# A change to a kernel

A Trainium2 kernel in Tile. Each change is traced through the code before it is run; then its result is given, and at the end why.

## The kernel

This version passes the check below.

~~~python
from contextlib import ExitStack
import concourse.bass as bass
import concourse.tile as tile
from concourse import mybir
from concourse.bass import ts
from concourse.masks import make_causal_mask, make_identity
from concourse._compat import with_exitstack
F32 = mybir.dt.float32
F32R = mybir.dt.float32r
U8 = mybir.dt.uint8
AF = mybir.ActivationFunctionType
ALU = mybir.AluOpType
AX = mybir.AxisListType
ROTARY_BASE = 10000.0
INFTY_APPROX = 1e30
LN_EPS = 1e-5
@with_exitstack
def kernel_body(
    ctx: ExitStack,
    tc: tile.TileContext,
    x: bass.AP,
    wq: bass.AP,
    wk: bass.AP,
    wv: bass.AP,
    wo: bass.AP,
    k0: bass.AP,
    k1: bass.AP,
    k2: bass.AP,
    s0: bass.AP,
    s1: bass.AP,
    s2: bass.AP,
    cos_t: bass.AP,
    sin_t: bass.AP,
    out: bass.AP,
):
    nc = tc.nc
    P = 128
    B, T, M = x.shape
    H, D = wq.shape[1], wq.shape[2]
    HD = H * D
    F0, F1 = k0.shape[1], k1.shape[1]
    NT = T // P
    NM = M // P
    NF0, NF1 = F0 // P, F1 // P
    VH = 512 // D
    HALF = D // 2
    N_SLOTS = B * H
    wpool = ctx.enter_context(tc.tile_pool(name="weights", bufs=1))
    cpool = ctx.enter_context(tc.tile_pool(name="consts", bufs=1))
    xpool = ctx.enter_context(tc.tile_pool(name="x", bufs=2))
    npool = ctx.enter_context(tc.tile_pool(name="xn", bufs=1))
    hpool = ctx.enter_context(tc.tile_pool(name="ffn", bufs=1))
    work = ctx.enter_context(tc.tile_pool(name="work", bufs=2))
    small = ctx.enter_context(tc.tile_pool(name="small", bufs=8))
    ps_mm = ctx.enter_context(tc.tile_pool(name="ps_mm", bufs=2, space=bass.MemoryType.PSUM))
    ps_s = ctx.enter_context(tc.tile_pool(name="ps_s", bufs=2, space=bass.MemoryType.PSUM))
    ps_t = ctx.enter_context(tc.tile_pool(name="ps_t", bufs=2, space=bass.MemoryType.PSUM))
    ps_y = ctx.enter_context(tc.tile_pool(name="ps_y", bufs=1, space=bass.MemoryType.PSUM))
    def load_x(b):
        t = xpool.tile([P, NT, M], F32, tag="x", name=f"x_{b}")
        nc.sync.dma_start(t, x[b].rearrange("(c p) m -> p c m", p=P))
        return t
    xs = {0: xpool.tile([P, NT, M], F32, tag="x", name="x_0")}
    for c in range(NT):
        (nc.scalar if c % 2 else nc.sync).dma_start(xs[0][:, c, :], x[0, ts(c, P), :])
    wv_sb = wpool.tile([P, NM, HD], F32, tag="wv", name="wv_sb")
    wq_sb = wpool.tile([P, NM, HD], F32, tag="wq", name="wq_sb")
    wk_sb = wpool.tile([P, NM, HD], F32, tag="wk", name="wk_sb")
    def load_w(engine, sb, w, h0, h1):
        engine.dma_start(
            sb[:, :, h0 * D : h1 * D],
            w[:, h0:h1, :].rearrange("(c p) h d -> p c (h d)", p=P),
        )
    cos_sb = cpool.tile([P, T], F32, tag="cos", name="cos_sb")
    sin_sb = cpool.tile([P, T], F32, tag="sin", name="sin_sb")
    s_sb = cpool.tile([P, 3], F32, tag="s", name="s_sb")
    k0_sb = [
        hpool.tile([P, 2, F0], U8, tag="h1h", name=f"k0_{c}", bufs=2) for c in range(NM)
    ]
    k1_sb = work.tile([P, NF0, F1], U8, tag="v", name="k1_sb")
    k2_sb = hpool.tile([P, NF1, M], U8, tag="h1l", name="k2_sb", bufs=2)
    wo_sb = wpool.tile([P, H, M], F32, tag="wo", name="wo_sb")
    load_w(nc.sync, wq_sb, wq, 0, 2)
    load_w(nc.scalar, wk_sb, wk, 0, 2)
    nc.sync.dma_start(cos_sb, cos_t)
    nc.scalar.dma_start(sin_sb, sin_t)
    for i, s in enumerate((s0, s1, s2)):
        nc.scalar.dma_start(s_sb[:, i : i + 1], s.partition_broadcast(P))
    load_w(nc.sync, wv_sb, wv, 0, VH)
    for c in range(NM):
        nc.sync.dma_start(k0_sb[c], k0.rearrange("(i c p) f -> c p i f", p=P, c=NM)[c])
    load_w(nc.sync, wq_sb, wq, 2, H)
    load_w(nc.sync, wk_sb, wk, 2, H)
    nc.sync.dma_start(k1_sb, k1.rearrange("(c p) f -> p c f", p=P))
    load_w(nc.sync, wv_sb, wv, VH, H)
    nc.sync.dma_start(wo_sb, wo.rearrange("h d m -> d h m"))
    nc.sync.dma_start(k2_sb, k2.rearrange("(c p) f -> p c f", p=P))
    ident = cpool.tile([P, P], F32, tag="ident", name="ident")
    make_identity(nc, ident)
    causal = cpool.tile([P, P], F32, tag="causal", name="causal")
    make_causal_mask(nc, causal, mask_val=-INFTY_APPROX)
    half_sb = cpool.tile([P, NT], F32, tag="half", name="half_sb")
    nc.gpsimd.memset(half_sb, -0.5)
    w0_sb = wpool.tile([P, NM, F0], F32R, tag="w0", name="w0_sb")
    w1_sb = wpool.tile([P, NF0, F1], F32R, tag="w1", name="w1_sb")
    w2_sb = wpool.tile([P, NF1, M], F32R, tag="w2", name="w2_sb")
    sg_sb = cpool.tile([P, 3], F32, tag="sg", name="sg_sb")
    sg2_sb = cpool.tile([P, 3], F32, tag="sg2", name="sg2_sb")
    nsg_sb = cpool.tile([P, 3], F32, tag="nsg", name="nsg_sb")
    ab_sb = cpool.tile([P, 3], F32, tag="ab", name="ab_sb")
    c_sb = cpool.tile([P, 1], F32, tag="c", name="c_sb")
    def make_scales():
        neg = small.tile([P, 3], F32, tag="neg", name="neg", bufs=1)
        nc.vector.tensor_scalar(neg, s_sb, 0.0, None, ALU.is_lt)
        nc.vector.tensor_scalar(sg_sb, s_sb, 0.0, None, ALU.is_gt)
        nc.vector.tensor_tensor(sg_sb, sg_sb, neg, ALU.subtract)
        nc.vector.tensor_scalar(sg2_sb, sg_sb, 2.0, None, ALU.mult)
        nc.vector.tensor_scalar(nsg_sb, sg_sb, -1.0, None, ALU.mult)
        nc.vector.tensor_tensor(ab_sb, s_sb, sg_sb, ALU.mult)
        nc.vector.tensor_scalar(c_sb, ab_sb[:, 0:1], ab_sb[:, 1:2], 8.0, ALU.mult, ALU.mult)
        nc.vector.tensor_tensor(c_sb, c_sb, ab_sb[:, 2:3], ALU.mult)
    def make_w0():
        for c in range(NM):
            kb = hpool.tile([P, F0], F32, tag="h0h", name=f"kb_{c}")
            nc.vector.tensor_scalar(kb, k0_sb[c][:, 1, :], sg_sb[:, 0:1], None, ALU.mult)
            nc.vector.scalar_tensor_tensor(
                w0_sb[:, c, :], k0_sb[c][:, 0, :], sg_sb[:, 0:1], kb, ALU.mult, ALU.subtract
            )
    def make_w1(reduced, raised):
        for c in range(NF0):
            if c % 2:
                behind(nc.scalar.activation(
                    w1_sb[:, c, :], k1_sb[:, c, :], AF.Identity,
                    bias=nsg_sb[:, 1:2], scale=sg2_sb[:, 1:2],
                ), raised)
            else:
                behind(nc.vector.tensor_scalar(
                    w1_sb[:, c, :], k1_sb[:, c, :], sg2_sb[:, 1:2], sg_sb[:, 1:2],
                    ALU.mult, ALU.subtract,
                ), reduced)
    def make_w2(reduced):
        behind(nc.vector.tensor_scalar(
            w2_sb, k2_sb, sg2_sb[:, 2:3], sg_sb[:, 2:3], ALU.mult, ALU.subtract
        ), reduced)
    def behind(instruction, after):
        if after is not None:
            tc.add_manual_dep(instruction.ins, after.ins.name, mybir.DependencyInfo(
                mybir.DependencyClass.NoSync, mybir.DependencyReason.DATA
            ), reason="in its slot")
    xns, xnTs, halves = {}, {}, {}
    def layernorm(b, after=None):
        xt = xs[b]
        st = small.tile([P, NT, nc.vector.BN_STATS_DIM], F32, tag="st", name=f"st_{b}", bufs=2)
        mv = small.tile([P, NT, nc.vector.BN_AGGR_DIM], F32, tag="mv", name=f"mv_{b}", bufs=2)
        for c in range(NT):
            begun = nc.vector.bn_stats(st[:, c, :], xt[:, c, :])
            behind(begun, after)
            nc.vector.bn_aggr(mv[:, c, :], st[:, c, :])
        rs = small.tile([P, NT], F32, tag="rs", name=f"rs_{b}", bufs=2)
        nc.gpsimd.tensor_scalar(rs, mv[:, :, 1], LN_EPS, None, ALU.add)
        raised = nc.gpsimd.tensor_tensor(rs, rs, half_sb, ALU.pow)
        xn = npool.tile([P, NT, M], F32, tag="xn", name=f"xn_{b}")
        for c in range(NT):
            nc.vector.tensor_scalar(
                xn[:, c, :], xt[:, c, :], mv[:, c, 0:1], rs[:, c : c + 1],
                ALU.subtract, ALU.mult,
            )
        xns[b] = xn
        return raised
    def transpose_xn(b):
        xn = xns.pop(b)
        xnT = npool.tile([P, NM, T], F32, tag="xnT", name=f"xnT_{b}")
        xh = npool.tile([P, NM, T], F32R, tag="xh", name=f"xh_{b}")
        xl = npool.tile([P, NM, T], F32R, tag="xl", name=f"xl_{b}")
        xnTs[b], halves[b] = xnT, (xh, xl)
        ready = []
        for m in range(NM):
            pt = ps_t.tile([P, T], F32, tag="t", name=f"pxn_{b}_{m}")
            for c in range(NT):
                nc.tensor.transpose(pt[:, ts(c, P)], xn[:, c, ts(m, P)], ident)
            nc.vector.tensor_copy(xnT[:, m, :], pt)
            if b == 0 and m == NM - 1:
                make_scales()
            ready.append(pt)
            if b or m:
                for n, pt in enumerate(ready, m + 1 - len(ready)):
                    nc.scalar.activation(xh[:, n, :], pt, AF.Identity, scale=c_sb)
                    nc.vector.scalar_tensor_tensor(
                        xl[:, n, :], xnT[:, n, :], c_sb, xh[:, n, :].bitcast(F32),
                        ALU.mult, ALU.subtract,
                    )
                ready.clear()
            yield
    vts, qks, probs, oTs = {}, {}, {}, {}
    def project_v(b, g):
        xnT = xnTs[b]
        vt = work.tile([P, NT, VH * D], F32, tag="v", name=f"v_{b}_{g}")
        vts[b, g] = vt
        for c in range(NT):
            pv = ps_mm.tile([P, T], F32, tag="mm", name=f"pv_{b}_{g}_{c}")
            for m in range(NM):
                nc.tensor.matmul(
                    pv, xnT[:, m, ts(c, P)], wv_sb[:, m, ts(g, VH * D)],
                    start=(m == 0), stop=(m == NM - 1),
                )
            nc.scalar.copy(vt[:, c, :], pv)
            yield
    def project_qk(g):
        b, h = divmod(g, H)
        res = []
        for name, w in (("q", wq_sb), ("k", wk_sb)):
            pq = ps_mm.tile([P, T], F32, tag="mm", name=f"p{name}_{b}_{h}")
            for m in range(NM):
                nc.tensor.matmul(
                    pq, w[:, m, ts(h, D)], xnTs[b][:, m, :],
                    start=(m == 0), stop=(m == NM - 1),
                )
            sw = work.tile([P, T], F32, tag="sw", name=f"sw{name}_{b}_{h}")
            nc.scalar.copy(sw[0:HALF, :], pq[HALF:D, :])
            nc.scalar.copy(sw[HALF:D, :], pq[0:HALF, :])
            rt = work.tile([P, T], F32, tag=f"{name}T", name=f"{name}T_{b}_{h}")
            nc.vector.tensor_tensor(rt, pq, cos_sb, ALU.mult)
            nc.gpsimd.tensor_tensor(sw, sw, sin_sb, ALU.mult)
            nc.gpsimd.tensor_tensor(rt, rt, sw, ALU.add)
            res.append(rt)
        qks[g] = res
    def score_row(g, ic):
        qT, kT = qks[g]
        n = (ic + 1) * P
        ps = ps_s.tile([P, T], F32, tag="s", name=f"s_{g}_{ic}")
        nc.tensor.matmul(ps[:, :n], qT[:, ts(ic, P)], kT[:, :n], start=True, stop=True)
        nc.vector.tensor_tensor(ps[:, ts(ic, P)], ps[:, ts(ic, P)], causal, ALU.add)
        nmax = small.tile([P, 1], F32, tag="nmax", name=f"nmax_{g}_{ic}")
        reduced = nc.vector.tensor_reduce(nmax, ps[:, :n], AX.X, ALU.max, negate=True)
        p = work.tile([P, n], F32, tag=f"p{ic}", name=f"p_{g}_{ic}")
        l = small.tile([P, 1], F32, tag="l", name=f"l_{g}_{ic}")
        raised = nc.scalar.activation(p, ps[:, :n], AF.Exp, bias=nmax, accum_out=l)
        rl = small.tile([P, 1], F32, tag="rl", name=f"rl_{g}_{ic}")
        nc.vector.reciprocal(rl, l)
        nc.gpsimd.tensor_scalar(p, p, rl, 1.0, ALU.mult, ALU.mult)
        probs.setdefault(g, []).append(p)
        return reduced, raised
    def transpose_p(g, jc, pts):
        n = (NT - jc) * P
        pt = ps_t.tile([P, T], F32, tag="t", name=f"pp_{g}_{jc}")
        for ic in range(jc, NT):
            nc.tensor.transpose(pt[:, ts(ic - jc, P)], probs[g][ic][:, ts(jc, P)], ident)
        pT = work.tile([P, n], F32, tag=f"pT{jc}", name=f"pT_{g}_{jc}")
        if jc % 2 == 0:
            nc.vector.tensor_copy(pT, pt[:, :n])
        else:
            nc.scalar.copy(pT, pt[:, :n])
        pts.append(pT)
    def attend(g, pts):
        b, h = divmod(g, H)
        vt = vts[b, h // VH]
        po = ps_t.tile([P, T], F32, tag="t", name=f"po_{g}")
        for jc in range(NT):
            nc.tensor.matmul(
                po[:, jc * P :], vt[:, jc, ts(h % VH, D)], pts[jc],
                start=(jc == 0), stop=(jc == NT - 1),
            )
        oT = work.tile([P, T], F32, tag="oT", name=f"oT_{g}")
        nc.vector.tensor_copy(oT, po)
        oTs[g] = oT
        del probs[g]
    ys, y_done = {}, {}
    N_Y = H + 2 * NF1
    def add_y(b, lhsT, rhs):
        if b not in ys:
            ys[b] = [
                ps_y.tile([P, 2, M], F32, tag=f"y{i}", name=f"y{i}_{b}")
                for i in range(NT // 2)
            ]
            y_done[b] = [0] * NT
        for c in range(NT):
            nc.tensor.matmul(
                ys[b][c // 2][:, c % 2, :], lhsT[:, ts(c, P)], rhs,
                start=(y_done[b][c] == 0 and c % 2 == 0), stop=(y_done[b][c] == N_Y - 1),
                skip_group_check=True,
            )
            y_done[b][c] += 1
            yield
    def project_o(g):
        b, h = divmod(g, H)
        for _ in add_y(b, oTs.pop(g), wo_sb[:, h, :]):
            pass
    def store(b):
        assert y_done[b] == [N_Y] * NT
        xt = xs.pop(b)
        for i in range(NT // 2):
            rows = xt[:, 2 * i : 2 * i + 2, :]
            nc.vector.tensor_tensor(rows, rows, ys[b][i], ALU.add)
            nc.sync.dma_start(
                out[b, 2 * i * P : 2 * (i + 1) * P, :].rearrange("(c p) m -> p c m", p=P),
                rows,
            )
    h0s, h1s = {}, {}
    def ffn0(b, f):
        if f == 0:
            h0s[b] = [
                hpool.tile([P, NF0, T], F32R, tag=f"h0{n}", name=f"h0{n}_{b}") for n in "hl"
            ]
        ph = ps_mm.tile([P, T], F32, tag="mm", name=f"ph0_{b}_{f}")
        for c in range(NM):
            for i in range(2):
                nc.tensor.matmul(
                    ph, w0_sb[:, c, ts(f, P)], halves[b][i][:, c, :],
                    start=(c == 0 and i == 0), stop=(c == NM - 1 and i == 1),
                )
                if c < NM - 1 or i == 0:
                    yield
        hi, lo = h0s[b][0][:, f, :], h0s[b][1][:, f, :]
        nc.scalar.activation(hi, ph, AF.Relu)
        nc.vector.scalar_tensor_tensor(lo, ph, 0.0, hi.bitcast(F32), ALU.max, ALU.subtract)
        yield
    def ffn1(b, f):
        ph = ps_mm.tile([P, T], F32, tag="mm", name=f"ph1_{b}_{f}")
        for c in range(NF0):
            for i in range(2):
                nc.tensor.matmul(
                    ph, w1_sb[:, c, ts(f, P)], h0s[b][i][:, c, :],
                    start=(c == 0 and i == 0), stop=(c == NF0 - 1 and i == 1),
                )
                if c < NF0 - 1 or i == 0:
                    yield
        hi = hpool.tile([P, T], F32R, tag="h1h", name=f"h1h_{b}_{f}", bufs=2)
        lo = hpool.tile([P, T], F32R, tag="h1l", name=f"h1l_{b}_{f}", bufs=2)
        nc.scalar.activation(hi, ph, AF.Relu)
        nc.vector.scalar_tensor_tensor(lo, ph, 0.0, hi.bitcast(F32), ALU.max, ALU.subtract)
        h1s[b, f] = (hi, lo)
        yield
    def ffn2(b, f):
        for r in h1s.pop((b, f)):
            yield from add_y(b, r, w2_sb[:, f, :])
    def some(gen, n):
        for _ in range(n):
            if next(gen, gen) is gen:
                return
    def rest(*gens):
        for gen in gens:
            for _ in gen:
                pass
    def scale_wq(engine, h0, h1, after):
        for c in range(NM):
            cols = wq_sb[:, c, h0 * D : h1 * D]
            if engine is nc.scalar:
                behind(engine.mul(cols, cols, 1.0 / D), after)
            else:
                behind(engine.tensor_scalar(cols, cols, 1.0 / D, None, ALU.mult), after)
    def turn(g, part, pts):
        if 0 <= g < N_SLOTS:
            transpose_p(g, 2 * part, pts)
            transpose_p(g, 2 * part + 1, pts)
    def first_slot():
        l0 = [ffn0(0, f) for f in range(NF0)]
        project_qk(1)
        pv = project_v(0, 0)
        next(pv)
        next(pv)
        for ic in range(NT):
            reduced, raised = score_row(0, ic)
            rest(l0[ic])
            next(pv, None)
        scale_wq(nc.scalar, 2, H, raised)
        rest(*l0[NT:])
        make_w1(reduced, raised)
    def slot_of_head_0(g):
        b = g // H
        pts = []
        if b < B:
            l0 = [ffn0(b, f) for f in range(NF0)]
            project_qk(g + 1)
        else:
            l0 = [iter(())] * NF0
        last = ffn2(b - 1, NF1 - 1)
        for ic in range(NT):
            if b < B:
                score_row(g, ic)
            if ic == 0:
                rest(ffn2(b - 1, NF1 - 2))
            elif ic == 1:
                rest(ffn1(b - 1, NF1 - 1))
            else:
                rest(l0[ic - 2])
        turn(g - 1, 0, pts)
        rest(l0[2])
        project_o(g - 2)
        rest(l0[3])
        turn(g - 1, 1, pts)
        rest(l0[4])
        attend(g - 1, pts)
        rest(l0[5])
        some(last, NT)
        rest(l0[6], last, l0[7])
    def slot_of_head_1(g):
        b = g // H
        pts = []
        if b < B:
            project_qk(g + 1)
            xs_next(b + 1)
            tile = ffn1(b, 0)
        else:
            tile = iter(())
        for ic, n in enumerate((0, 4, 3, 3)):
            if b < B:
                reduced, _ = score_row(g, ic)
            if ic == 0 and g > 1:
                project_o(g - 2)
            some(tile, n)
        if g == 1:
            make_w2(reduced)
        turn(g - 1, 0, pts)
        some(tile, 4)
        turn(g - 1, 1, pts)
        rest(tile)
        if g - 1 < N_SLOTS:
            attend(g - 1, pts)
        if b:
            store(b - 1)
    def slot(g):
        b, h = divmod(g, H)
        pts = []
        if g + 1 < N_SLOTS:
            project_qk(g + 1)
        tile = ffn1(b, h - 1)
        turned = transpose_xn(b + 1) if h == H - 2 and b + 1 < B else iter(())
        for ic in range(NT):
            reduced, _ = score_row(g, ic)
            if ic == 0:
                rest(ffn2(b, h - 2))
            else:
                some(tile, 4)
            if ic % 2 == 0:
                next(turned, None)
        turn(g - 1, 0, pts)
        project_o(g - 2)
        turn(g - 1, 1, pts)
        rest(tile)
        attend(g - 1, pts)
        if h == 2:
            for gv in range(1, HD // (VH * D)):
                rest(project_v(b, gv))
        if b + 1 < B:
            if h == H - 4:
                layernorm(b + 1, reduced)
            if h == H - 1:
                rest(project_v(b + 1, 0))
    def xs_next(b):
        if b < B:
            xs[b] = load_x(b)
    with tc.manual_schedule(engines={mybir.EngineType.PE}):
        with tc.manual_schedule(engines={mybir.EngineType.DVE}):
            scale_wq(nc.gpsimd, 0, 2, layernorm(0))
            rest(transpose_xn(0))
            project_qk(0)
            make_w0()
        first_slot()
        for g in range(1, N_SLOTS + 2):
            (slot_of_head_0, slot_of_head_1, slot)[min(g % H, 2)](g)
_INS = [
    "L0_attn_x", "L0_attn_wq", "L0_attn_wk", "L0_attn_wv", "L0_attn_wo",
    "L0_ffn_k0", "L0_ffn_k1", "L0_ffn_k2", "L0_ffn_s0", "L0_ffn_s1", "L0_ffn_s2",
]
_OUTS = [((16, 512, 256), "float32")]
def _rope_tables(length, width):
    import numpy as np
    half = width // 2
    freqs = np.power(
        np.float32(ROTARY_BASE), -np.arange(half, dtype=np.float32) / np.float32(half)
    ).astype(np.float32)
    radians = freqs[:, None] * np.arange(length, dtype=np.float32)[None, :]
    cos, sin = np.cos(radians), np.sin(radians)
    return (
        np.concatenate([cos, cos]).astype(np.float32),
        np.concatenate([-sin, sin]).astype(np.float32),
    )
def kernel(**inputs):
    import numpy as _np
    import concourse.bacc as _bacc
    import concourse.tile as _tile
    from concourse import mybir as _mybir
    from concourse.bass_utils import run_bass_kernel_spmd as _run
    nc = _bacc.Bacc("TRN2", target_bir_lowering=False, num_devices=1)
    arrays, args = {}, []
    def give(name, a):
        arrays[name] = a
        args.append(nc.dram_tensor(name, a.shape, _mybir.dt.from_np(a.dtype), kind="ExternalInput").ap())
    for name in _INS:
        give(f"in_{name}_dram", _np.ascontiguousarray(inputs[name]))
    length = inputs["L0_attn_x"].shape[1]
    width = inputs["L0_attn_wq"].shape[2]
    for name, a in zip(("cos", "sin"), _rope_tables(length, width)):
        give(f"{name}_dram", a)
    for i, (shape, dtype) in enumerate(_OUTS):
        dt = _mybir.dt.from_np(_np.dtype(dtype))
        args.append(nc.dram_tensor(f"out_{i}_dram", shape, dt, kind="ExternalOutput").ap())
    with _tile.TileContext(nc) as tc:
        kernel_body(tc, *args)
    r = _run(nc, [arrays], core_ids=[0])
    got = tuple(r.results[0][f"out_{i}_dram"] for i in range(len(_OUTS)))
    return got[0]
~~~

## The check

Each version is built for the chip and then run in the instruction-level simulator with its race detector on. The run must end, and the outputs must be finite and agree with the reference within bounds. A version can fail by a data race, a semaphore race, a deadlock, NaN or inf, wrong values, a read of memory that it has not written, or a refusal by the build. The simulator fills memory that was never written with NaN and refuses most reads of bytes that still belong to an earlier tile. Tile gives a tile its slot at its first write; tiles of one tag take their slots in the order in which the code first writes them, while other ready work may be reordered; a deadlock over slots is found when the kernel is built. The race detector takes semaphore waits and drains, with what follows from them, as order. Queue order serves between TensorE's matmuls and transposes, except in the row-tile case below; on another engine it does not order a compute instruction's write after an earlier compute instruction's read, whatever the distance. It also counts as data races, when nothing orders them, two engines on one PSUM bank and 32-partition quadrant, reads included; two matmuls from different row tiles of one tiling mode into one bank and quadrant; and two Pool instructions in which different Q7 cores both read or both write the same 16 partitions, the cores being counted from each operand's start partition. A wait on an engine's compute instruction covers its earlier compute instructions. Most reads of SBUF or PSUM bytes last written under another tensor's name are refused, padding included.

## Change 1, to the kernel above

~~~diff
--- before.py
+++ after.py
@@ -52,9 +52,9 @@
     hpool = ctx.enter_context(tc.tile_pool(name="ffn", bufs=1))
     work = ctx.enter_context(tc.tile_pool(name="work", bufs=2))
     small = ctx.enter_context(tc.tile_pool(name="small", bufs=8))
-    ps_mm = ctx.enter_context(tc.tile_pool(name="ps_mm", bufs=2, space=bass.MemoryType.PSUM))
+    ps_mm = ctx.enter_context(tc.tile_pool(name="ps_mm", bufs=3, space=bass.MemoryType.PSUM))
     ps_s = ctx.enter_context(tc.tile_pool(name="ps_s", bufs=2, space=bass.MemoryType.PSUM))
-    ps_t = ctx.enter_context(tc.tile_pool(name="ps_t", bufs=2, space=bass.MemoryType.PSUM))
+    ps_t = ctx.enter_context(tc.tile_pool(name="ps_t", bufs=1, space=bass.MemoryType.PSUM))
     ps_y = ctx.enter_context(tc.tile_pool(name="ps_y", bufs=1, space=bass.MemoryType.PSUM))
     def load_x(b):
         t = xpool.tile([P, NT, M], F32, tag="x", name=f"x_{b}")
@@ -175,7 +175,8 @@
         xnTs[b], halves[b] = xnT, (xh, xl)
         ready = []
         for m in range(NM):
-            pt = ps_t.tile([P, T], F32, tag="t", name=f"pxn_{b}_{m}")
+            pool, tag = (ps_t, "t") if b else (ps_s, "s")
+            pt = pool.tile([P, T], F32, tag=tag, name=f"pxn_{b}_{m}")
             for c in range(NT):
                 nc.tensor.transpose(pt[:, ts(c, P)], xn[:, c, ts(m, P)], ident)
             nc.vector.tensor_copy(xnT[:, m, :], pt)
@@ -191,7 +192,12 @@
                     )
                 ready.clear()
             yield
-    vts, qks, probs, oTs = {}, {}, {}, {}
+    Q = 32
+    NQ = P // Q
+    NB = NT * (NT + 1) // 2
+    vts, qks, zts, pTs, oTs = {}, {}, {}, {}, {}
+    def block(ic, jc):
+        return ic * (ic + 1) // 2 + jc
     def project_v(b, g):
         xnT = xnTs[b]
         vt = work.tile([P, NT, VH * D], F32, tag="v", name=f"v_{b}_{g}")
@@ -232,38 +238,41 @@
         nc.vector.tensor_tensor(ps[:, ts(ic, P)], ps[:, ts(ic, P)], causal, ALU.add)
         nmax = small.tile([P, 1], F32, tag="nmax", name=f"nmax_{g}_{ic}")
         reduced = nc.vector.tensor_reduce(nmax, ps[:, :n], AX.X, ALU.max, negate=True)
-        p = work.tile([P, n], F32, tag=f"p{ic}", name=f"p_{g}_{ic}")
+        p = work.tile([P, n], F32, tag=f"p{ic}", name=f"p_{g}_{ic}", bufs=1)
         l = small.tile([P, 1], F32, tag="l", name=f"l_{g}_{ic}")
         raised = nc.scalar.activation(p, ps[:, :n], AF.Exp, bias=nmax, accum_out=l)
         rl = small.tile([P, 1], F32, tag="rl", name=f"rl_{g}_{ic}")
         nc.vector.reciprocal(rl, l)
         nc.gpsimd.tensor_scalar(p, p, rl, 1.0, ALU.mult, ALU.mult)
-        probs.setdefault(g, []).append(p)
+        if ic == 0:
+            zts[g] = work.tile([P, NQ, NB, Q], F32, tag="z", name=f"z_{g}")
+        nc.vector.transpose(
+            zts[g][:, :, block(ic, 0) : block(ic + 1, 0), :].rearrange("p j c a -> p c j a"),
+            p.rearrange("p (c j a) -> p c j a", j=NQ, a=Q),
+        )
         return reduced, raised
-    def transpose_p(g, jc, pts):
-        n = (NT - jc) * P
-        pt = ps_t.tile([P, T], F32, tag="t", name=f"pp_{g}_{jc}")
-        for ic in range(jc, NT):
-            nc.tensor.transpose(pt[:, ts(ic - jc, P)], probs[g][ic][:, ts(jc, P)], ident)
-        pT = work.tile([P, n], F32, tag=f"pT{jc}", name=f"pT_{g}_{jc}")
-        if jc % 2 == 0:
-            nc.vector.tensor_copy(pT, pt[:, :n])
-        else:
-            nc.scalar.copy(pT, pt[:, :n])
-        pts.append(pT)
-    def attend(g, pts):
+    def spread(g):
+        zs = zts.pop(g)
+        pT = work.tile([P, NQ, NB, Q], F32, tag="pT", name=f"pT_{g}")
+        for i in range(NQ):
+            for j in range(NQ):
+                nc.sync.dma_start(pT[ts(j, Q), i, :, :], zs[ts(i, Q), j, :, :])
+        pTs[g] = pT
+    def attend(g):
+        if not 0 <= g < N_SLOTS:
+            return
         b, h = divmod(g, H)
-        vt = vts[b, h // VH]
+        vt, pT = vts[b, h // VH], pTs.pop(g)
         po = ps_t.tile([P, T], F32, tag="t", name=f"po_{g}")
         for jc in range(NT):
-            nc.tensor.matmul(
-                po[:, jc * P :], vt[:, jc, ts(h % VH, D)], pts[jc],
-                start=(jc == 0), stop=(jc == NT - 1),
-            )
+            for ic in range(jc, NT):
+                nc.tensor.matmul(
+                    po[:, ts(ic, P)], vt[:, jc, ts(h % VH, D)], pT[:, :, block(ic, jc), :],
+                    start=(jc == 0 and ic == 0), stop=(jc == ic), skip_group_check=True,
+                )
         oT = work.tile([P, T], F32, tag="oT", name=f"oT_{g}")
         nc.vector.tensor_copy(oT, po)
         oTs[g] = oT
-        del probs[g]
     ys, y_done = {}, {}
     N_Y = H + 2 * NF1
     def add_y(b, lhsT, rhs):
@@ -348,10 +357,6 @@
                 behind(engine.mul(cols, cols, 1.0 / D), after)
             else:
                 behind(engine.tensor_scalar(cols, cols, 1.0 / D, None, ALU.mult), after)
-    def turn(g, part, pts):
-        if 0 <= g < N_SLOTS:
-            transpose_p(g, 2 * part, pts)
-            transpose_p(g, 2 * part + 1, pts)
     def first_slot():
         l0 = [ffn0(0, f) for f in range(NF0)]
         project_qk(1)
@@ -362,12 +367,12 @@
             reduced, raised = score_row(0, ic)
             rest(l0[ic])
             next(pv, None)
+        spread(0)
         scale_wq(nc.scalar, 2, H, raised)
         rest(*l0[NT:])
         make_w1(reduced, raised)
     def slot_of_head_0(g):
         b = g // H
-        pts = []
         if b < B:
             l0 = [ffn0(b, f) for f in range(NF0)]
             project_qk(g + 1)
@@ -383,19 +388,16 @@
                 rest(ffn1(b - 1, NF1 - 1))
             else:
                 rest(l0[ic - 2])
-        turn(g - 1, 0, pts)
-        rest(l0[2])
+        if b < B:
+            spread(g)
         project_o(g - 2)
-        rest(l0[3])
-        turn(g - 1, 1, pts)
-        rest(l0[4])
-        attend(g - 1, pts)
-        rest(l0[5])
+        rest(l0[2], l0[3])
+        attend(g - 1)
+        rest(l0[4], l0[5])
         some(last, NT)
         rest(l0[6], last, l0[7])
     def slot_of_head_1(g):
         b = g // H
-        pts = []
         if b < B:
             project_qk(g + 1)
             xs_next(b + 1)
@@ -410,17 +412,14 @@
             some(tile, n)
         if g == 1:
             make_w2(reduced)
-        turn(g - 1, 0, pts)
-        some(tile, 4)
-        turn(g - 1, 1, pts)
+        if b < B:
+            spread(g)
         rest(tile)
-        if g - 1 < N_SLOTS:
-            attend(g - 1, pts)
+        attend(g - 1)
         if b:
             store(b - 1)
     def slot(g):
         b, h = divmod(g, H)
-        pts = []
         if g + 1 < N_SLOTS:
             project_qk(g + 1)
         tile = ffn1(b, h - 1)
@@ -433,11 +432,10 @@
                 some(tile, 4)
             if ic % 2 == 0:
                 next(turned, None)
-        turn(g - 1, 0, pts)
+        spread(g)
         project_o(g - 2)
-        turn(g - 1, 1, pts)
         rest(tile)
-        attend(g - 1, pts)
+        attend(g - 1)
         if h == 2:
             for gv in range(1, HD // (VH * D)):
                 rest(project_v(b, gv))
~~~

### Trace

1. The hunks, in order.
 - Pools: `ps_mm` 2→3 and `ps_t` 2→1.
 - `transpose_xn`: batch 0 draws `pxn` from `ps_s`, tag "s".
 - New `Q`, `NQ`, `NB`, `block`, and the dicts `zts`, `pTs`.
 - `score_row`: tags `p0..p3` get bufs=1. A tile of tag "z" is filled by `nc.vector.transpose`.
 - `transpose_p` is removed. `spread` does 16 SBUF-to-SBUF DMAs into tag "pT".
 - `attend` uses ten 128-column matmuls.
 - `turn` is removed, and `spread`/`attend` are placed in the slot functions.

2. Shapes. x is (16,512,256), so NT=4 and NM=2. `sw` halves fill 128 rows, so D=128, HALF=64 and VH=4. `l0[7]` gives NF0=8. The `ffn1`/`ffn2` indices need NF1=H, and the two V groups fit H=8. NQ=4 and NB=10.

3. PSUM. `ps_mm` 3, `ps_s` 2, `ps_t` 1, and y0 and y1 one each (2·256·4 = 2048 bytes) make 8 banks. The Trainium skill's PSUM page gives 8 banks of 2 KiB, so this is exact.

4. SBUF, in bytes per partition, small tiles padded to 32.
 - weights: wv, wq, wk, wo, w0, w2 at 8192 = 49152, and w1 32768, giving 81920.
 - consts: 2048+2048+512+512+7·32 = 5344.
 - x: 8192. npool: 4·4096 = 16384.
 - ffn: h0h and h0l 32768, h1h and h1l 8192, giving 40960.
 - work: v 16384; sw, qT, kT, oT 16384; p 512+1024+1536+2048 = 5120 once; z 4·10·32·4 = 5120 twice = 10240; pT 10240. Sum 58368.
 - small: nmax, l, rl 768; st 192; mv 64; rs 64; neg 32. Sum 1120.
 
 The total is 212288. The skill's SBUF page leaves 224−16, about 208 KiB. It fits by about 500 bytes, with bn dims of 6 and 2 assumed.

5. Does one `ps_t` slot, or the borrowed `ps_s`, jam the in-order PE? Batch 0 holds `pxn_0_0` until m=1, because `if b or m` delays its ACT read. Two tiles are therefore live together, and `ps_s` has two slots. Their readers need only `c_sb`, which `make_scales` writes on DVE after the second copy, with no third tile in between. For b≥1 each `pxn` is read in its own step, so one slot frees before the next. `po_g` is released by the `oT` copy. No cycle appears.

6. Does the DVE transpose give the intended blocks? The skill states 32×32 blocks only. For ic=3 the input is [128, c=4, j=4, a=32] and the output view is [128,4,4,32] with steps 32, 320, 1 elements over c, j, a. For ic=0, c counts 1. Both views end in runs of 32 and shapes match. Hence z[32i+a', j, block(ic,c), a] = p[32i+a, 128c+32j+a']. Input and output are in SBUF and start at partition 0. Blocks 0, 1–2, 3–5 and 6–9 are written, so all ten are filled.

7. `spread`: `pT[ts(j, Q), i, :, :]` receives `zs[ts(i, Q), j, :, :]`. So pT[32j+a', i, blk, a] = p[query 32i+a, key 128c+32j+a']. For i=0, j=0 it covers rows 0–31; for i=3, j=3 rows 96–127. Sixteen pairs cover 4 partition groups × 4 i values, so pT has no hole. Partitions come from dim 0 on both sides, with runs of 320 contiguous elements. These are plain copies, so the skill's X-bar hazard does not arise.

8. Is a DMA reading z before the transposes land, or a matmul reading pT before 16 DMAs land? Both are pool tiles accessed by name, so Tile derives the waits from access history. Each DMA is a separate access, and the waits cover all 16.

9. `attend` flags. (jc,ic)=(0,0) has start and clears the bank's bits. (0,1), (0,2), (0,3) find clear bits and overwrite their own 128 columns. (1,1) through (3,3) find set bits and add. That is the skill's idiom of `first_mm` only on the first matmul with disjoint columns. `stop=(jc == ic)` falls on the last product for each ic, and `skip_group_check=True` is passed. The moving view `pT[:, :, block(ic, jc), :]` is [128,4,32], i.e. 128 columns in query order 32i+a, equal in count to `po[:, ts(ic, P)]`. Key rows match `vt[:, jc, ...]`, which holds sequence rows of chunk jc.

10. Slot lifetimes. p with bufs=1: `p_{g+1}_ic` waits for the transpose of `p_g_ic`, which needs only ACT, Pool and DVE in its own slot. z_g needs z_{g-2} free, whose DMAs are traced two slots earlier. pT_g needs pT_{g-2}, whose reader `attend(g-2)` is traced in slot g−1. Two bufs suffice and no first write depends on a later reader.

11. Trips.
 - g=0: `spread(0)` follows its four rows.
 - g=1: `spread(1)`, `attend(0)`; `project_o` is skipped.
 - g=2: `project_o(0)` finds oT_0, then `attend(1)`.
 - g=8: `spread(8)`, `project_o(6)`, `attend(7)` with v_0_1.
 - g=128: no spread, `project_o(126)`, `attend(127)`.
 - g=129: `project_o(127)`, and `attend(128)` returns by its range test. `store(15)` asserts N_Y = 8+16 = 24 additions per chunk, which is unchanged.
 
 Every `pTs.pop` has a prior `spread`.

12. FFN generators: head 1 runs 0+4+3+3 steps then `rest(tile)`. Head 0 finishes all eight `l0` tiles before `ffn1(b,0)` reads h0. `h1s` order is unchanged.

13. V slots. v_{b,1} is written after `attend` of head 1 at h=2, when v_{b-1,1} was last used in slot h=0. v_{b+1,0} at h=7 follows the last use of v_{b,0} at h=4. Both are free.

14. Sync queue. `load_x(b+1)` needs the slot that `store(b-1)` releases although it is traced earlier. The added spreads on the same queue depend on neither, and SP is not under a manual schedule, so they can be placed ahead.

15. Weighing. No race, hole or cycle was found, and the index map and accumulation come out exact. The remaining risks are the SBUF margin of about 500 bytes and the builder's acceptance of the four-dimensional fp32 DVE transpose, on whose detailed limits the Trainium skill does not say more. The riskiest new access is the matmul read of `pT`, closed by the 16 tracked DMAs in `spread` and the full cover of step 7. A pass is the likelier outcome.

Verdict before the run: it passes the check (chance of passing: 79 in 100).

### Result

The version passed the check.

## Why change 1 passed

A near version deadlocked:

~~~text
DeadlockException: Deadlock detected!
Tile pxn_0_1_173 (needed by I-174, InstMatmult from kernel.py::180) is waiting for a slot of tag 't' of pool 'ps_t' (bufs=1); all of that tag's slots are held by pxn_0_0_167.
Tile x_2_1596 (needed by I-1597, InstDMACopy from kernel.py::61) is waiting for a slot of tag 'x' of pool 'x' (bufs=2); all of that tag's slots are held by x_0_88, x_1_410.
If the tiles on a line above must be live at the same time, raise bufs= for their tag or give some of them another tag.
  line 495, in kernel: with _tile.TileContext(nc) as tc:
~~~

From that version to this one:

~~~diff
--- before.py
+++ after.py
@@ -176,5 +176,6 @@
         ready = []
         for m in range(NM):
-            pt = ps_t.tile([P, T], F32, tag="t", name=f"pxn_{b}_{m}")
+            pool, tag = (ps_t, "t") if b else (ps_s, "s")
+            pt = pool.tile([P, T], F32, tag=tag, name=f"pxn_{b}_{m}")
             for c in range(NT):
                 nc.tensor.transpose(pt[:, ts(c, P)], xn[:, c, ts(m, P)], ident)
~~~

The easiest break is the cut of `ps_t` to bufs=1 while batch 0 needs two `pxn` tiles alive.

For b=0, `if b or m:` skips the ACT read of `pxn_0_0` at m=0. That read happens only after `make_scales()` has written `c_sb`. `make_scales()` follows the `tensor_copy` of `pxn_0_1` in the manually scheduled DVE order, and that copy needs the transposes into `pxn_0_1`.

With one slot this is a circle. `pxn_0_1` waits for the slot of `pxn_0_0`, whose last reader waits for `c_sb`, which stands behind the copy of `pxn_0_1`. The near version's message states the first link: `pxn_0_1_173` waits on tag 't' with bufs=1, held by `pxn_0_0_167`. The other links come from the code. The `x_2_1596` line is likely a consequence, since `store(0)` frees `x_0_88` only after the blocked work.

`pool, tag = (ps_t, "t") if b else (ps_s, "s")` gives batch 0 two slots, so both tiles coexist. For b≥1 `c_sb` already exists and each tile is read in its own step, so one `ps_t` slot suffices. In the kernel before the change, bufs=2 on `ps_t` protected the same code.

The banks stay at 3+2+1+2 = 8.

On a chip. No chip run of this version is shown, and a pass in the simulator leaves that open.

The trace in hindsight. The forecast was right, and step 5 decided it: it saw two live `pxn` tiles and the delayed ACT read.

Step 10 is false in "needs only ACT, Pool and DVE". The transpose of `p_g_ic` also rests on the TensorE score matmul, and its write to z needs the slot that the sync-queue DMAs of z_{g-2} release. No cycle follows.

Step 13 names only `v_{b-1,1}` as the earlier holder. For b=0 it is `k1_sb`, read by `make_w1` in the first slot.

The sizes F0, F1 and H are inferred, not printed. The result settles that the build accepts the SBUF total and the DVE transpose views, the two doubts of step 15.

To carry over. When a PSUM pool's bufs is cut, find each place where a tile's last read is deferred past the first write of the next tile of its tag, and follow what that read waits for through any manually ordered engine.
